# A change to a kernel

A Trainium2 kernel in raw Bass. Each change is traced through the code before it is run; then its result is given, and at the end why.

## The inputs

The reference program's inputs, by name, type and shape:

~~~text
x: float32 [1250, 512]
src: int32 [20000]
dst: int32 [20000]
L0_gnn_W1: float32 [512, 1024]
L0_gnn_att_src1: float32 [4, 256]
L0_gnn_att_dst1: float32 [4, 256]
L0_gnn_b1: float32 [1024]
L0_gnn_W2: float32 [1024, 1024]
L0_gnn_att_src2: float32 [4, 256]
L0_gnn_att_dst2: float32 [4, 256]
L0_gnn_b2: float32 [1024]
L0_gnn_fcW: float32 [1024, 512]
L0_gnn_fcb: float32 [512]
L0_ffn_gate_w: float32 [8, 512]
L0_ffn_gate_b: float32 [8]
L0_ffn_w1: float32 [8, 512, 2048]
L0_ffn_b1: float32 [8, 2048]
L0_ffn_w2: float32 [8, 2048, 512]
L0_ffn_b2: float32 [8, 512]
~~~

## The kernel

This version passes the check below. Parts that the changes do not touch are left out, as marked.

~~~python
import numpy as np
from contextlib import ExitStack
import concourse.bass as bass
from concourse import mybir
from concourse.bass import ds
N, E = 1250, 20000
D, HEADS, HID, C1 = 512, 4, 256, 1024
NE, TOPK, FF = 8, 2, 2048
CAP = int(1.2 * N / NE)
SLOPE, EPS_LN, EPS_SM = 0.2, 1e-5, 1e-16
P = 125
# ... lines 12 to 17 stand in the diff
GC = 4
NG = NCH // GC
# ... lines 20 to 38 stand in the diff
        def sem(name):
            return ctx.enter_context(nc.semaphore(name))
        areaA = sb("areaA", [128, NT * HEADS * HX])
        areaB = sb("areaB", [128, KC * N])
        areaC = sb("areaC", [128, NT * N])
        areaW = sb("areaW", [128, KC * C1])
        def view(area, at, n, d=f32):
            size = {f32: 1, i32: 1}.get(d, 2)
            cols = -(-n // size)
            v = area[:, at:at + cols]
            return (v if d == f32 else v.bitcast(d))[:, 0:n], at + cols
        a = 0
        wideI, a = view(areaA, a, 2 * N - P, bf16)
        iotaN, a = view(areaA, a, N, f16)
# ... lines 53 to 66 left out
        hx = areaA[:, :].rearrange("p (t h c) -> p t h c", t=NT, h=HEADS)
        W1s = areaB[:, 0:KD * C1].rearrange("p (k c) -> p k c", k=KD)
        xnT = areaB[:, KD * C1:KD * C1 + KD * N].rearrange("p (k n) -> p k n", k=KD)
        featT = areaB[:, :].rearrange("p (k n) -> p k n", k=KC)
        CT, _ = view(areaC, 0, NT * N, i16)
        mask, _ = view(areaC, NT * N // 2, NT * N, bf16)
# ... lines 73 to 94 stand in the diff
        cmp2 = cmp2.rearrange("p (t a b) -> p t a b", t=NT, a=NE)
        ohT = ohT.rearrange("p (k n) -> p k n", k=2)
# ... lines 97 to 107 stand in the diff
        work = sb("work", [128, NT * D + 2 * 2 * D])
        att_bc = work[:, 0:2 * C1].rearrange("p (a c) -> p a c", a=2)
        watt = work[:, 2 * C1:4 * C1].rearrange("p (a c) -> p a c", a=2)
        ring = work[:, 0:(4 + RING) * HALF].rearrange("p (r n) -> p r n", r=4 + RING)
        rbc = [[ring[:, 0], ring[:, 1]], [ring[:, 2], ring[:, 3]]]
        pring = ring[:, 4:4 + RING]
        osum = work[:, (4 + RING) * HALF:(4 + RING) * HALF + 5 * HX].rearrange("p (t c) -> p t c", t=5)
        junkb = work[:, (4 + RING) * HALF:(4 + RING) * HALF + N].bitcast(bf16).rearrange("p (b n) -> p b n", b=2)
        x2 = work[:, 0:NT * D].rearrange("p (t d) -> p t d", t=NT)
        identF = sb("identF", [128, 128])
        identB = sb("identB", [128, 128], bf16)
        byhead = sb("byhead", [8, 9 * P + N + 2 * P])
        sel = byhead[0:8, 0:9 * P].rearrange("p (r n) -> p r n", r=9)
# ... lines 121 to 131 stand in the diff
            v, s = view(small, s, n, d)
            return v
        wa = [sm(KD * 8).rearrange("p (k r) -> p k r", k=KD), sm(KC * 8).rearrange("p (k r) -> p k r", k=KC)]
        asd = sm(NT * 8).rearrange("p (t r) -> p t r", t=NT)
        as02 = sm(NT * 4).rearrange("p (t r) -> p t r", t=NT)
        mx = sm(NT * 4).rearrange("p (t r) -> p t r", t=NT)
        mlk = sm(NT * 4).rearrange("p (t r) -> p t r", t=NT)
        rr = sm(NT * 8).rearrange("p (t r) -> p t r", t=NT)
        stat = sm(NT * 6).rearrange("p (t r) -> p t r", t=NT)
        mv = sm(NT * 2).rearrange("p (t r) -> p t r", t=NT)
        sd = sm(NT)
        rstd = sm(NT)
# ... lines 144 to 148 left out
        ones = sm(128)
        gmm = sm(2)
        gdiag = sm(2 * NG).rearrange("p (a g) -> p a g", a=2)
        tlo = sm(1)
        thi = sm(1)
        gup = sm(NG)
        gdn = sm(NG)
# ... lines 156 to 158 left out
        bnd = sm(4)
        tri10 = sm(NT)
        bndI = sm(3 * NT, i32)
        red = sm(NT)
        red2 = sm(NT)
        eiota = sm(NE)
        lowE = sm(NE * NE).rearrange("p (a b) -> p a b", a=NE)
        lowP = sm(P)
# ... lines 167 to 178 stand in the diff
        (l_edge, l_grp, l_x, l_W1, l_att0, l_att1, l_W2, l_fcW, l_v1, l_v2, l_v3, l_fcb, l_gb, l_zero,
         l_outs) = [sem("l_" + n) for n in
                    "edge grp x W1 att0 att1 W2 fcW v1 v2 v3 fcb gb zero outs".split()]
        l_xr = [sem("l_x0"), sem("l_x1")]
        (pool_const, edge_f, grp_f, edge_T, edge_cols, g_bc, g_cols, g_rows, g_ready, v_T, v_cols) = [
            sem(n) for n in ("pool_const edge_f grp_f edge_T edge_cols g_bc g_cols g_rows g_ready v_T v_cols").split()]
        var_eps, std, xn_ready, xn_T, xnT_ready = [sem(n) for n in "var_eps std xn_ready xn_T xnT_ready".split()]
        oh_ready, oh_free, c_done, ctmp_ready, mask_ready, c_T, ct_ready = [
            sem(n) for n in "oh_ready oh_free c_done ctmp_ready mask_ready c_T ct_ready".split()]
        watt_ready, watt_used, wa_ready = [sem(n) for n in "watt_ready watt_used wa_ready".split()]
        rows_mm, rows_ready, cols_T, cols_ready, mbc, m_tile, h_mm, h_ready, r_cols, r_T, rowsR_ready = [
            sem(n) for n in
            "rows_mm rows_ready cols_T cols_ready mbc m_tile h_mm h_ready r_cols r_T rowsR_ready".split()]
        sel_cur, sel_used, side_mm, side_out, low_ready, top_ready, exp_ready, p_ready, p_used, sums, o_dve, \
            o_act, o_norm = [sem(n) for n in
                             "sel_cur sel_used side_mm side_out low_ready top_ready exp_ready p_ready p_used "
                             "sums o_dve o_act o_norm".split()]
        fc_mm, x2b, x2_ready, xr_used = [sem(n) for n in "fc_mm x2b x2_ready xr_used".split()]
        var2, std2, xn2_ready, xn2_T, xn2T_ready, lg_mm, lg_sub, lg_exp = [
            sem(n) for n in "var2 std2 xn2_ready xn2_T xn2T_ready lg_mm lg_sub lg_exp".split()]
        routed, rt_T, rt_rows, cnt_mm, cnt_used, slots_ready, scat = [
            sem(n) for n in "routed rt_T rt_rows cnt_mm cnt_used slots_ready scat".split()]
        w1_in = [sem("w1_in0"), sem("w1_in1")]
        w2_in = [sem("w2_in0"), sem("w2_in1")]
# ... lines 203 to 214 stand in the diff
                self.eng, self.sem, self.n = eng, sm_, 0
            def link(self, ins):
                ins.then_inc(self.sem, 1)
                self.n = self.n + 1
                self.eng.wait_ge(self.sem, self.n)
        block = ctx.enter_context(nc.Block())
        @block.sync
        def _(sp):
# ... lines 223 to 227 left out
            sp.dma_start(vrow, mb1.rearrange("e (m p) -> (e m) p", p=128)).then_inc(l_v1, 16)
            sp.dma_start(vrow2[0:32, :], mb2.rearrange("e (m p) -> (e m) p", p=128)).then_inc(l_v2, 16)
            sp.dma_start(vrow2[32:40, :], b1.rearrange("(m p) -> m p", p=128)).then_inc(l_v2, 16)
            sp.dma_start(vrow2[40:48, :], b2.rearrange("(m p) -> m p", p=128)).then_inc(l_v2, 16)
            sp.dma_start(vrow3[0:NE, :], gate_w).then_inc(l_v3, 16)
            sp.dma_start(gb_bc[0:P, :], gate_b.rearrange("(a e) -> a e", a=1).to_broadcast([P, NE])).then_inc(l_gb, 16)
# ... lines 234 to 240 stand in the diff
            sp.dma_start(fcWs[:, :, :], fcW.rearrange("(k p) c -> p k c", p=128)).then_inc(l_fcW, 16)
            sp.wait_ge(sums, 5 * 2 * 2 * HEADS)
            sp.dma_start(fcb_bc[0:P, :], fcb.rearrange("(a e) -> a e", a=1).to_broadcast([P, D])).then_inc(l_fcb, 16)
            for t in range(NT):
                if t >= 2:
                    sp.wait_ge(xr_used, t - 1)
                sp.dma_start(xring[0:P, t % 2, :], x[P * t:P * t + P, :]).then_inc(l_xr[t % 2], 16)
            w1_v = w1.rearrange("e (k p) c -> e p k c", p=128)
# ... lines 249 to 284 stand in the diff
            g = nc.gpsimd
            st.link(g.memset(identF[:], 0.0))
            st.link(g.affine_select(out=identF[:], in_=identF[:], compare_op=ALU.not_equal, fill=1.0, base=0,
                                    pattern=[[-1, 128]], channel_multiplier=1))
            g.memset(ones[:], 1.0).then_inc(pool_const, 1)
            g.iota(tlo[0:NT, :], pattern=[[0, 1]], base=0, channel_multiplier=P,
                   allow_small_or_imprecise_dtypes=True).then_inc(pool_const, 1)
            g.iota(thi[0:NT, :], pattern=[[0, 1]], base=P - 1, channel_multiplier=P,
                   allow_small_or_imprecise_dtypes=True).then_inc(pool_const, 1)
            g.iota(gup[0:NT, :], pattern=[[1, NG]], base=1, channel_multiplier=0,
                   allow_small_or_imprecise_dtypes=True).then_inc(pool_const, 1)
            g.iota(gdn[0:NT, :], pattern=[[-1, NG]], base=NG, channel_multiplier=0,
                   allow_small_or_imprecise_dtypes=True).then_inc(pool_const, 1)
            g.iota(eiota[:, :], pattern=[[1, NE]], base=0, channel_multiplier=0,
                   allow_small_or_imprecise_dtypes=True).then_inc(pool_const, 1)
            g.iota(iotaN[:, :], pattern=[[1, N]], base=0, channel_multiplier=0,
                   allow_small_or_imprecise_dtypes=True).then_inc(pool_const, 1)
            st.link(g.memset(tri10[0:NT, :], 1.0))
            g.affine_select(out=tri10[0:NT, :], in_=tri10[0:NT, :], compare_op=ALU.is_gt, fill=0.0, base=0,
                            pattern=[[1, NT]], channel_multiplier=-1).then_inc(pool_const, 1)
            g.tensor_copy(identB[:], identF[:]).then_inc(pool_const, 1)
            g.memset(zrow[:, :, :], 0.0).then_inc(zeros_ready, 1)
            st.link(g.memset(wideI[:, :], 0.0))
            g.affine_select(out=wideI[:, :], in_=wideI[:, :], compare_op=ALU.not_equal, fill=1.0, base=N - P,
                            pattern=[[-1, 2 * N - P]], channel_multiplier=1).then_inc(pool_const, 1)
            st.link(g.memset(lowE[:, :, :], 1.0))
            g.affine_select(out=lowE[:, :, :], in_=lowE[:, :, :], compare_op=ALU.is_gt, fill=0.0, base=0,
                            pattern=[[1, NE], [-1, NE]], channel_multiplier=0).then_inc(pool_const, 1)
            st.link(g.memset(lowP[:, :], 1.0))
            g.affine_select(out=lowP[:, :], in_=lowP[:, :], compare_op=ALU.is_gt, fill=0.0, base=0,
                            pattern=[[-1, P]], channel_multiplier=1).then_inc(pool_const, 1)
            st.link(g.memset(sel[:, :, :], 0.0))
            g.affine_select(out=sel[:, :, :], in_=sel[:, :, :], compare_op=ALU.not_equal, fill=1.0, base=0,
                            pattern=[[-1, 9], [0, P]], channel_multiplier=1).then_inc(pool_const, 1)
            for l in range(2):
                av = ((as1, ad1), (as2, ad2))[l]
                if l:
# ... lines 322 to 324 left out
                    g.memset(hx[:, :, :, HID:HX], 1.0).then_inc(pool_const, 1)
                    pool.wait_ge(watt_used, 2 * KD)
# ... lines 327 to 331 left out
                for k in range((KD, KC)[l]):
                    for i in range(2):
# ... lines 334 to 336 left out
                        g.tensor_tensor(out=watt[:, i, :], in0=(W1s, W2s)[l][:, k, :], in1=att_bc[:, i, :],
                                        op=ALU.mult).then_inc(watt_ready, 1)
            def select_heads(l):
                with pool.Fori(0, HEADS + 1) as h:
                    n = h + l * (HEADS + 1)
                    pool.wait_ge(sel_used, n + 1)
                    for i in range(2):
                        ins = g.tensor_copy(selcur[:, i, :], sel[:, ds(h + 4 * i, 1), :].rearrange("p a n -> p (a n)"))
                        ins.then_inc(sel_cur, 1)
            for l in range(2):
                select_heads(l)
            pool.wait_ge(l_fcb, 16)
            pool.wait_ge(side_mm, 2 * SIDES)
            for t in range(NT):
# ... lines 351 to 372 stand in the diff
            def settle():
                act.sem_inc(settled, 1)
            act.wait_ge(var_eps, 1)
            sc.activation(sd[0:P, :], sd[0:P, :], ACT.Sqrt).then_inc(std, 1)
            for t in range(NT):
                act.wait_ge(xn_T, t + 1)
                sc.activation(xnT[:, :, P * t:P * t + P],
                              bank(6 + t % 2, KD * P).rearrange("p (k n) -> p k n", k=KD), ACT.Copy).then_inc(xnT_ready, 1)
            def counts_out(t, par, first):
                act.wait_ge(c_done, t + 1)
                if not first:
                    act.wait_ge(c_T, 3 * t - 3)
                    act.wait_ge(mask_ready, t - 1)
                sc.activation(ctmp[0:P, par, :], PS[0:P, 1536 * par:1536 * par + N], ACT.Copy).then_inc(ctmp_ready, 1)
            def counts_T_out(t, par):
                for q in range(3):
                    b = (4, 4, 2)[q]
                    act.wait_ge(c_T, 3 * t + q + 1)
# ... lines 391 to 397 stand in the diff
            with act.Fori(1, NT // 2) as q:
                for par in range(2):
                    counts_out(q * 2 + par, par, False)
                    counts_T_out(q * 2 + par - 1, 1 - par)
            counts_T_out(NT - 1, 1)
            def layer(l):
                act.wait_ge(rows_mm, l + 1)
                sc.activation(rowsA, PS[0:8, 0:N], ACT.Copy).then_inc(rows_ready, 1)
                for t in range(NT):
                    for c in range(2):
                        n = 2 * NT * l + 2 * t + c
                        act.wait_ge(h_mm, n + 1)
                        if n == 0:
                            act.wait_ge(pool_const, CONST["hx"])
                        sc.activation(hx[0:P, t, 2 * c:2 * c + 2, 0:HID],
                                      bank(6 + c, 512, P).rearrange("p (h n) -> p h n", h=2), ACT.Copy).then_inc(h_ready, 1)
                act.wait_ge(r_T, l + 1)
                for q in range(3):
                    n = (500, 500, 250)[q]
                    sc.activation(rowsR[:, 500 * q:500 * q + n], bank(q, n, 8), ACT.Copy).then_inc(rowsR_ready, 1)
                bcol = vcols[:, 32 + 8 * l:40 + 8 * l]
                def side(n, kind, half, h):
# ... lines 420 to 423 left out
                    else:
                        src_ = PS[:, 2560:2560 + 640].rearrange("p (t n) -> p t n", t=5)[:, :, 0:P]
# ... lines 426 to 430 left out
                def sums_out(b, u, first):
                    if not first:
                        act.wait_ge(side_mm, s0 + 4 * u)
                    for it in (1, 3):
                        act.wait_ge(sums, b * 5 - 4 + it)
                        sc.activation(osum[0:P, it, :], bank(it, HX, P), ACT.Copy).then_inc(o_act, 1)
                def half_body(h, half, first, second=False):
# ... lines 438 to 440 left out
                    for j in range(NT + 1):
                        if j < NT:
# ... lines 443 to 449 left out
                            sc.activation(pring[0:P, j % RING, :], rbc[half][1][0:P, :], ACT.Identity,
                                          bias=as02[0:P, j, ds(h, 1)]).then_inc(low_ready, 1)
# ... lines 452 to 461 left out
                if l == 0:
                    act.wait_ge(watt_used, 2 * (KD + KC))
# ... lines 464 to 475 left out
            for t in range(NT):
                act.wait_ge(var2, t + 1)
                sc.activation(sd[0:P, t:t + 1], sd[0:P, t:t + 1], ACT.Sqrt).then_inc(std2, 1)
                if t >= 1:
                    tokens_T_out = t - 1
                    act.wait_ge(xn2_T, t)
                    sc.activation(xn2T[:, (t - 1) % 2, :, :],
                                  bank(2 + (t - 1) % 2, KD * P).rearrange("p (k n) -> p k n", k=KD),
                                  ACT.Copy).then_inc(xn2T_ready, 1)
            act.wait_ge(xn2_T, NT)
            sc.activation(xn2T[:, (NT - 1) % 2, :, :],
                          bank(2 + (NT - 1) % 2, KD * P).rearrange("p (k n) -> p k n", k=KD),
                          ACT.Copy).then_inc(xn2T_ready, 1)
            act.wait_ge(lg_sub, 1)
            sc.activation(prob[0:P, :, :], prob[0:P, :, :], ACT.Exp).then_inc(lg_exp, 1)
# ... lines 491 to 502 stand in the diff
                    act.wait_ge(xg_T, 2 * e + q + 1)
                    sc.activation(xgT[:, par, 2 * q:2 * q + 2, :],
                                  bank(q, 2 * CAPP).rearrange("p (k n) -> p k n", k=2), ACT.Copy).then_inc(xgT_ready, 1)
                for m in range(FM):
                    act.wait_ge(up_mm, e * FM + m + 1)
                    settle()
                    sc.activation(hT[:, m, :], bank(2 + m % 2, CAPP), ACT.Gelu,
                                  bias=b1cols[:, ds(e * FM + m, 1)]).then_inc(up_ready, 1)
# ... lines 511 to 514 left out
        def _(dve):
# ... lines 516 to 524 left out
            v.tensor_scalar(sd[0:P, :], mv[0:P, :, 1], EPS_LN, None, ALU.add).then_inc(var_eps, 1)
# ... lines 526 to 531 left out
            dve.wait_ge(pool_const, CONST["gdn"])
            v.tensor_scalar(gdiag[0:NG, 0, :], identF[0:NG, 0:NG], gmm[0:NG, 0:1], None, ALU.mult)
            v.tensor_scalar(gdiag[0:NG, 1, :], identF[0:NG, 0:NG], gmm[0:NG, 1:2], None, ALU.mult).then_inc(g_cols, 1)
            dve.wait_ge(std, 1)
            st.link(v.reciprocal(rstd[0:P, :], sd[0:P, :]))
            for t in range(NT):
                v.tensor_scalar(xs[0:P, t, :], xs[0:P, t, :], mv[0:P, t, 0:1], rstd[0:P, t:t + 1],
                                ALU.subtract, ALU.mult).then_inc(xn_ready, 1)
# ... lines 540 to 583 left out
            def att_sums(l, k):
                for i in range(2):
                    dve.wait_ge(watt_ready, 2 * k + i + 1 + 2 * KD * l)
                    v.tensor_reduce(out=wa[l][:, ds(k, 1), 4 * i:4 * i + 4],
                                    in_=watt[:, i, :].rearrange("p (h c) -> p h c", h=HEADS).unsqueeze(1),
                                    axis=AX.X, op=ALU.add).then_inc(watt_used, 1)
# ... lines 590 to 598 left out
            def layer(l):
# ... lines 600 to 639 left out
                def divide(b):
                    dve.wait_ge(o_dve, 3 * b)
                    dve.wait_ge(o_act, 2 * b)
                    v.tensor_scalar(rsum[0:P, 0, :], osum[0:P, :, HID], EPS_SM, None, ALU.add).then_inc(s_eps, 1)
                    dve.wait_ge(s_eps, b)
                    v.reciprocal(rsum[0:P, 1, :], rsum[0:P, 0, :]).then_inc(s_inv, 1)
                    dve.wait_ge(s_inv, b)
                    v.tensor_tensor(out=osum[0:P, :, 0:HID], in0=osum[0:P, :, 0:HID],
                                    in1=rsum[0:P, 1, :].unsqueeze(2).to_broadcast([P, 5, HID]), op=ALU.mult).then_inc(o_norm, 1)
                def half_body(h, half, first, second=False):
                    u = 2 * h + half
                    b = 2 * HEADS * l + u
                    dve.wait_ge(side_out, s0 + (2 if first else 4 if second else 4 * u - 2))
                    for j in range(NT + 1):
                        if j < NT:
                            dve.wait_ge(low_ready, b * NT + j + 1)
                            p = pring[0:P, j % RING, :]
                            v.scalar_tensor_tensor(out=p, in0=rbc[half][0][0:P, :], scalar=asd[0:P, j, ds(h, 1)], in1=p,
                                                   op0=ALU.add, op1=ALU.max).then_inc(top_ready, 1)
# ... lines 659 to 669 left out
                sums_out(2 * HEADS * (l + 1), 2 * HEADS, False)
                divide(2 * HEADS * (l + 1))
            assert NT // 2 - 1 == KD
            for l in range(2):
                layer(l)
# ... lines 675 to 687 stand in the diff
            pr = prob[0:P, :, :]
            def over_tiles(col):
                return col.unsqueeze(1).to_broadcast([P, NT, NE])
            def over_experts(col):
                return col.unsqueeze(2).to_broadcast([P, NT, NE])
            st.link(v.tensor_tensor(out=pr, in0=bank(4, NT * NE, P).rearrange("p (t e) -> p t e", t=NT),
                                    in1=over_tiles(gb_bc[0:P, :]), op=ALU.add))
            st.link(v.tensor_reduce(out=red[0:P, :], in_=pr, axis=AX.X, op=ALU.max))
            v.tensor_tensor(out=pr, in0=pr, in1=over_experts(red[0:P, :]), op=ALU.subtract).then_inc(lg_sub, 1)
# ... lines 697 to 702 left out
            low_ = lowE[0:P, :, :].unsqueeze(1).to_broadcast([P, NT, NE, NE])
            c1v, c2v = cmp1[0:P], cmp2[0:P]
            dve.wait_ge(pool_const, CONST["lowP"])
            v.tensor_tensor(out=c1v, in0=pf, in1=pe_, op=ALU.is_gt)
            st.link(v.tensor_tensor(out=c2v, in0=pf, in1=pe_, op=ALU.is_equal))
            st.link(v.tensor_tensor(out=c2v, in0=c2v, in1=low_, op=ALU.mult))
            st.link(v.tensor_tensor(out=c1v, in0=c1v, in1=c2v, op=ALU.add))
# ... lines 710 to 737 stand in the diff
                v.tensor_scalar(junk[0:P, i % 2, P * t:N], row[:, P * t:N], own, None, ALU.is_gt, ALU.add,
                                accum_out=cnt[0:P, 1, k, t:t + 1])
# ... lines 740 to 785 stand in the diff
            pe.sem_inc(oh_free, GC)
            pe.sem_inc(sel_used, 1)
            pe.wait_ge(pool_const, CONST["ones"])
            def transpose(o, i_, n, k=None):
                return te.transpose(o, i_, identF[0:n, 0:n])
# ... lines 791 to 805 left out
            pe.wait_ge(pool_const, CONST["tri10"])
# ... lines 807 to 821 left out
            pe.wait_ge(pool_const, CONST["wideI"])
# ... lines 823 to 865 left out
            def layer(l):
# ... lines 867 to 930 left out
                def half_body(h, half, first, second=False):
                    u = 2 * h + half
                    b = 2 * HEADS * l + u
                    for j in range(NT):
# ... lines 935 to 948 left out
                        if j in (1, 3):
# ... lines 950 to 953 left out
                            if half == 0 and j == 3:
                                pe.wait_ge(side_mm, n + 1)
                                pe.sem_inc(sel_used, 1)
# ... lines 957 to 969 left out
                pe.sem_inc(sel_used, 1)
                pe.wait_ge(o_norm, 2 * HEADS * (l + 1))
                side(s0 + 8 * HEADS, 2, 1)
                side(s0 + 8 * HEADS + 1, 3, 1)
            for l in range(2):
# ... lines 975 to 1007 stand in the diff
                t, k = i // 2, i % 2
# ... lines 1009 to 1015 stand in the diff
            def expert(e, par, q, first):
                pe.wait_ge(xr_in[par], q * 16 + 16)
                for b in range(2):
                    if not (first and par == 0):
                        pe.wait_ge(xgT_ready, 2 * e - 1 + b)
# ... lines 1021 to 1026 left out
                for m in range(FM):
                    if not (first and par == 0 and m < 2):
                        pe.wait_ge(up_ready, e * FM + m - 1)
# ... lines 1030 to 1033 left out
                pe.wait_ge(w2_in[par], q * 16 + 16)
                for d in range(KD):
                    if not (first and par == 0 and d < 2):
                        pe.wait_ge(y_ready, e * KD + d - 1)
                    for m in range(FM):
                        if d == 0:
                            pe.wait_ge(up_ready, e * FM + m + 1)
# ... lines 1041 to 1046 left out
            def y_rows(e, par, d, first):
                pe.wait_ge(y_ready, e * KD + d + 1)
                if not (first and par == 0 and d < 2):
                    pe.wait_ge(er_ready, e * KD + d - 1)
# ... lines 1051 to 1073 left out
~~~

## The check

Each version is built for the chip and then run in the instruction-level simulator with its race detector on. The run must end, and the outputs must be finite and agree with the reference within bounds. A version can fail by a data race, a semaphore race, a deadlock, NaN or inf, wrong values, a read of memory that it has not written, or a refusal by the build. The simulator fills memory that was never written with NaN and refuses most reads of bytes that still belong to an earlier tile.

## Change 1, to the kernel above

~~~diff
--- before.py
+++ after.py
@@ -12,6 +12,7 @@
 NT = N // P
 HALF = 5 * P
 HX = HID + 1
+FCB = (0, 1, 5)
 CE = 125
 NCH = E // CE
 CR = NCH // 2
@@ -20,19 +21,23 @@
 CAPP = 188
 TS = CAPP // 2
 SLOTS = NE * CAPP
+ROW = D + 4
+PARTS = 3 * NE
+BIG = 2.0 ** 64
+BATCHES = ((0, 5), (5, 8), (8, NT))
 NO_SLOT = SLOTS
 FM = FF // 128
 KD = D // 128
 KC = C1 // 128
 MASKED = -1e30
 RING = 5
+SMALL = 1700
 SIDES = 8 * HEADS + 2
 def program(nc, x, src, dst, W1, as1, ad1, b1, W2, as2, ad2, b2, fcW, fcb,
             gate_w, gate_b, w1, mb1, w2, mb2, out):
     dt, ALU, ACT, AX = mybir.dt, mybir.AluOpType, mybir.ActivationFunctionType, mybir.AxisListType
     f32, bf16, f16, i32, i16 = dt.float32, dt.bfloat16, dt.float16, dt.int32, dt.int16
-    xg = nc.dram_tensor("xg", [SLOTS, D], f32, kind="Internal").ap()
-    eo = nc.dram_tensor("eo", [SLOTS + 1, D], f32, kind="Internal").ap()
+    xg = nc.dram_tensor("xg", [SLOTS, ROW], f32, kind="Internal").ap()
     with ExitStack() as ctx:
         def sb(name, shape, d=f32):
             return ctx.enter_context(nc.sbuf_tensor(name, shape, d))
@@ -73,22 +78,26 @@
         CT = CT.rearrange("p (t n) -> p t n", t=NT)
         mask = mask.rearrange("p (t n) -> p t n", t=NT)
         a = 0
-        xn2, a = view(areaC, a, NT * D)
+        xn2, a = view(areaC, a, NT * ROW)
         xn2 = xn2.rearrange("p (t d) -> p t d", t=NT)
         xn2T, a = view(areaC, a, 2 * KD * P)
         xn2T = xn2T.rearrange("p (b k n) -> p b k n", b=2, k=KD)
         fcb_bc, a = view(areaC, a, D)
         cmp1, a = view(areaC, a, NT * NE * NE)
         cmp2, a = view(areaC, a, NT * NE * NE)
-        wmT, a = view(areaC, a, N)
-        ohT, a = view(areaC, a, 2 * N)
+        wmT, a = view(areaC, a, N, bf16)
+        ohT, a = view(areaC, a, 2 * N, bf16)
         prob, a = view(areaC, a, NT * NE)
         wm, a = view(areaC, a, NT * NE)
         rank8, a = view(areaC, a, NT * NE)
-        oh2, a = view(areaC, a, 2 * NT * NE)
+        oh2, a = view(areaC, a, 2 * NT * PARTS)
+        wm3, a = view(areaC, a, NT * PARTS)
+        part, a = view(areaC, a, NT * NE, bf16)
         cnt, a = view(areaC, a, 3 * 2 * NT)
         prob, wm, rank8 = [v.rearrange("p (t e) -> p t e", t=NT) for v in (prob, wm, rank8)]
-        oh2 = oh2.rearrange("p (k t e) -> p k t e", k=2, t=NT)
+        part = part.rearrange("p (t e) -> p t e", t=NT)
+        oh2 = oh2.rearrange("p (k t a e) -> p k t a e", k=2, t=NT, a=3)
+        wm3 = wm3.rearrange("p (t a e) -> p t a e", t=NT, a=3)
         cnt = cnt.rearrange("p (a k t) -> p a k t", a=3, k=2)
         assert a <= NT * N
         cmp1 = cmp1.rearrange("p (t a b) -> p t a b", t=NT, a=NE)
@@ -97,11 +106,9 @@
         xs = areaW[:, 0:NT * D].rearrange("p (t d) -> p t d", t=NT)
         W2s = areaW[:, :].rearrange("p (k c) -> p k c", k=KC)
         fcWs = areaW[:, 0:KC * D].rearrange("p (k c) -> p k c", k=KC)
-        junk = areaW[:, KC * D:KC * D + 2 * N].rearrange("p (b n) -> p b n", b=2)
-        junk2 = areaW[:, KC * D + 2 * N:KC * D + 2 * N + 2 * P].rearrange("p (b n) -> p b n", b=2)
         WSZ = KD * FF
         w1s = [v[:, 0:WSZ].rearrange("p (k c) -> p k c", k=KD) for v in (areaA, areaB)]
-        w2s = [v[:, 0:WSZ].rearrange("p (k c) -> p k c", k=FM) for v in (areaC, areaW)]
+        w2s = [v[:, 0:WSZ].rearrange("p (k c) -> p k c", k=FM) for v in (areaW, areaC)]
         hT = areaC[:, WSZ:WSZ + FM * CAPP].rearrange("p (m n) -> p m n", m=FM)
         xring = areaA[:, WSZ:WSZ + 2 * D].rearrange("p (b d) -> p b d", b=2)
         xgT = areaB[:, WSZ:WSZ + 2 * KD * CAPP].rearrange("p (b k n) -> p b k n", b=2, k=KD)
@@ -121,11 +128,12 @@
         rowsA = byhead[0:8, 9 * P:9 * P + N]
         rowsR = rowsA
         selcur = byhead[0:8, 9 * P + N:].rearrange("p (r n) -> p r n", r=2)
-        xr = areaA[:, WSZ:WSZ + 2 * 2 * D].rearrange("p (b t d) -> p b t d", b=2, t=2)
+        xr = areaA[:, WSZ:WSZ + 2 * 2 * ROW].rearrange("p (b t d) -> p b t d", b=2, t=2)
         er = work[:, NT * D:NT * D + 2 * 2 * D].rearrange("p (b t d) -> p b t d", b=2, t=2)
         yT = areaC[:, WSZ + FM * CAPP:WSZ + FM * CAPP + 2 * CAPP].rearrange("p (b n) -> p b n", b=2)
-        grow = areaW[:, 0:8 * D].rearrange("p (b d) -> p b d", b=8)
-        small = sb("small", [128, 1620])
+        junk = work[:, NT * D:NT * D + N].bitcast(bf16).rearrange("p (b n) -> p b n", b=2)
+        junk2 = work[:, NT * D + N:NT * D + N + P].bitcast(bf16).rearrange("p (b n) -> p b n", b=2)
+        small = sb("small", [128, SMALL])
         s = 0
         def sm(n, d=f32):
             nonlocal s
@@ -167,12 +175,15 @@
         g2 = sm(2 * NT).rearrange("p (k t) -> p k t", k=2)
         e2 = sm(2 * NT).rearrange("p (k t) -> p k t", k=2)
         keep = sm(2 * NT).rearrange("p (k t) -> p k t", k=2)
+        g2big = sm(2 * NT).rearrange("p (k t) -> p k t", k=2)
+        idxI = sm(4, i32).rearrange("p (b t) -> p b t", b=2)
+        gate = sm(8).rearrange("p (b t) -> p b t", b=4)
         slotI = sm(2 * NT, i32).rearrange("p (k t) -> p k t", k=2)
-        assert s <= 1620, s
+        assert s <= SMALL, s
         vrow = areaA[:, 9400:9400 + 128]
         vrow2 = areaA[:, 9528:9528 + 128]
         vrow3 = areaA[:, 9656:9656 + D]
-        zrow = areaC[:, 0:12 * D].rearrange("p (t d) -> p t d", t=12)
+        zrow = areaC[:, 0:12 * ROW].rearrange("p (t d) -> p t d", t=12)
         PS = ctx.enter_context(nc.psum_tensor("PS", [128, 8 * 512], f32))
         def bank(b, n=512, p=128, at=0):
             return PS[0:p, 512 * b + at:512 * b + at + n]
@@ -203,12 +214,13 @@
         xr_in = [sem("xr_in0"), sem("xr_in1")]
         xg_T, xgT_ready, up_mm, up_ready, dn_mm, y_ready, y_T, er_ready = [
             sem(n) for n in "xg_T xgT_ready up_mm up_ready dn_mm y_ready y_T er_ready".split()]
-        er_out = [sem("er_out0"), sem("er_out1")]
-        fetched = [sem(f"fetched{i}") for i in range(4)]
-        sum_ready, s_eps, s_inv = sem("sum_ready"), sem("s_eps"), sem("s_inv")
+        er_out = sem("er_out")
+        er_in = [sem("er_in0"), sem("er_in1")]
+        er_zero, idx_ready, meta_step, gate_ready, s_eps, s_inv = [
+            sem(n) for n in "er_zero idx_ready meta_step gate_ready s_eps s_inv".split()]
         settled = sem("settled")
         zeros_ready = sem("zeros_ready")
-        CONST = {n: i + 1 for i, n in enumerate("ones tlo thi gup gdn eiota iotaN tri10 identB wideI lowE lowP sel hx".split())}
+        CONST = {n: i + 1 for i, n in enumerate("ones tlo thi gup gdn eiota iotaN tri10 identB wideI lowE lowP sel hx number".split())}
         dve_step, act_step, pool_step = sem("dve_step"), sem("act_step"), sem("pool_step")
         class Steps:
             def __init__(self, eng, sm_):
@@ -234,7 +246,6 @@
             sp.wait_ge(zeros_ready, 1)
             sp.dma_start(xg[0:12 * 124, :].rearrange("(p t) d -> p t d", t=12), zrow[0:124, :, :]).then_inc(l_zero, 16)
             sp.dma_start(xg[12 * 124:SLOTS, :], zrow[0:SLOTS - 12 * 124, 0, :]).then_inc(l_zero, 16)
-            sp.dma_start(eo[SLOTS:SLOTS + 1, :], zrow[0:1, 0, :]).then_inc(l_zero, 16)
             sp.wait_ge(xn_T, NT)
             sp.dma_start(W2s[:, :, :], W2.rearrange("(k p) c -> p k c", p=128)).then_inc(l_W2, 16)
             sp.wait_ge(h_mm, 2 * 2 * NT)
@@ -249,36 +260,28 @@
             w2_v = w2.rearrange("e (k p) c -> e p k c", p=128)
             sp.dma_start(w1s[0][:, :, :], w1_v[0]).then_inc(w1_in[0], 16)
             sp.wait_ge(fc_mm, NT)
+            sp.dma_start(w2s[0][:, :, :], w2_v[0]).then_inc(w2_in[0], 16)
             sp.dma_start(w1s[1][:, :, :], w1_v[1]).then_inc(w1_in[1], 16)
-            sp.wait_ge(cnt_used, 2 * NT)
-            sp.dma_start(w2s[1][:, :, :], w2_v[1]).then_inc(w2_in[1], 16)
+            for t in range(NT):
+                sp.wait_ge(var2, t + 1)
+                sp.dma_start(out[P * t:P * t + P, :], x2[0:P, t, :]).then_inc(l_outs, 16)
             sp.wait_ge(scat, 16 * 2 * NT)
-            sp.dma_start(w2s[0][:, :, :], w2_v[0]).then_inc(w2_in[0], 16)
             def load_rows(e, par):
                 sp.dma_start(xr[0:TS, par, :, :],
                              xg[ds(e * CAPP, CAPP), :].rearrange("(t p) d -> p t d", p=TS)).then_inc(xr_in[par], 16)
-            def store_rows(e, par):
-                sp.wait_ge(er_ready, 4 * e + 4)
-                sp.dma_start(eo[ds(e * CAPP, CAPP), :].rearrange("(t p) d -> p t d", p=TS),
-                             er[0:TS, par, :, :]).then_inc(er_out[par], 16)
             load_rows(0, 0)
             load_rows(1, 1)
+            sp.dma_start(w2s[1][:, :, :], w2_v[1]).then_inc(w2_in[1], 16)
             with sp.Fori(0, NE // 2 - 1) as q:
                 for par in range(2):
                     e = q * 2 + par
                     sp.wait_ge(xg_T, 2 * e + 2)
+                    sp.wait_ge(gate_ready, e + 1)
                     load_rows(e + 2, par)
                     sp.wait_ge(up_mm, FM * e + FM)
                     sp.dma_start(w1s[par][:, :, :], w1_v[ds(e + 2, 1)].rearrange("a p k c -> p (a k) c")).then_inc(w1_in[par], 16)
                     sp.wait_ge(dn_mm, 4 * e + 4)
                     sp.dma_start(w2s[par][:, :, :], w2_v[ds(e + 2, 1)].rearrange("a p k c -> p (a k) c")).then_inc(w2_in[par], 16)
-                    store_rows(e, par)
-            for e in (NE - 2, NE - 1):
-                store_rows(e, e % 2)
-            for t in range(NT):
-                sp.wait_ge(sum_ready, t + 1)
-                sp.dma_start(out[P * t:P * t + P, :], x2[0:P, t, :]).then_inc(l_outs, 16)
-            sp.wait_ge(l_outs, 16 * NT)
         @block.gpsimd
         def _(pool):
             st = Steps(pool, pool_step)
@@ -351,22 +354,38 @@
                 pool.wait_ge(l_xr[t % 2], 16 * (t // 2 + 1))
                 g.tensor_tensor(out=x2[0:P, t, :], in0=xring[0:P, t % 2, :], in1=fcb_bc[0:P, :],
                                 op=ALU.add).then_inc(xr_used, 1)
-            pool.wait_ge(l_zero, 48)
-            pool.wait_ge(slots_ready, 1)
-            for t in range(NT):
-                for k in range(2):
-                    g.indirect_dma_start(out=xg, out_offset=bass.IndirectOffsetOnAxis(ap=slotI[0:P, k, t:t + 1], axis=0),
-                                         in_=xn2[0:P, t, :], in_offset=None,
-                                         bounds_check=SLOTS - 1, oob_is_err=False).then_inc(scat, 16)
-            pool.wait_ge(er_out[0], 16 * NE // 2)
-            pool.wait_ge(er_out[1], 16 * NE // 2)
-            for i in range(2 * NT):
-                t, k = i // 2, i % 2
-                if i >= 4:
-                    pool.wait_ge(sum_ready, (i - 4) // 2 + 1)
-                g.indirect_dma_start(out=grow[0:P, i % 4, :], out_offset=None, in_=eo,
-                                     in_offset=bass.IndirectOffsetOnAxis(ap=slotI[0:P, k, t:t + 1], axis=0),
-                                     bounds_check=SLOTS, oob_is_err=False).then_inc(fetched[i % 4], 16)
+            g.iota(xn2[0:P, :, D:D + 1], pattern=[[-P, NT], [0, 1]], base=N, channel_multiplier=-1,
+                   allow_small_or_imprecise_dtypes=True).then_inc(pool_const, 1)
+            pool.wait_ge(l_zero, 32)
+            for n, (t0, t1) in enumerate(BATCHES):
+                pool.wait_ge(slots_ready, n + 1)
+                for t in range(t0, t1):
+                    for k in range(2):
+                        g.indirect_dma_start(out=xg, out_offset=bass.IndirectOffsetOnAxis(ap=slotI[0:P, k, t:t + 1], axis=0),
+                                             in_=xn2[0:P, t, :], in_offset=None,
+                                             bounds_check=SLOTS - 1, oob_is_err=False).then_inc(scat, 16)
+            g.memset(er[0:TS, :, :, :], 0.0).then_inc(er_zero, 1)
+            pool.wait_ge(er_zero, 1)
+            pool.wait_ge(l_outs, 16 * NT)
+            def add_rows(e, par, first):
+                pool.wait_ge(idx_ready, e + 1)
+                if not first:
+                    pool.wait_ge(er_out, e * 32)
+                for t in range(2):
+                    g.indirect_dma_start(out=er[0:TS, par, t, :], out_offset=None, in_=out,
+                                         in_offset=bass.IndirectOffsetOnAxis(ap=idxI[0:TS, par, t:t + 1], axis=0),
+                                         bounds_check=N - 1, oob_is_err=False).then_inc(er_in[par], 16)
+                pool.wait_ge(er_ready, e * KD + KD)
+                for t in range(2):
+                    g.indirect_dma_start(out=out, out_offset=bass.IndirectOffsetOnAxis(ap=idxI[0:TS, par, t:t + 1], axis=0),
+                                         in_=er[0:TS, par, t, :], in_offset=None,
+                                         bounds_check=N - 1, oob_is_err=False).then_inc(er_out, 16)
+            add_rows(0, 0, True)
+            add_rows(1, 1, False)
+            with pool.Fori(1, NE // 2) as q:
+                for par in range(2):
+                    add_rows(q * 2 + par, par, False)
+            pool.wait_ge(er_out, 32 * NE)
         @block.scalar
         def _(act):
             sc = nc.scalar
@@ -391,7 +410,7 @@
                     sc.activation(CT[0:P, 4 * q:4 * q + b, ds(t * P, P)],
                                   bank(6 + q % 2, b * P, P).rearrange("p (b n) -> p b n", b=b),
                                   ACT.Copy).then_inc(ct_ready, 1)
-            act.wait_ge(l_zero, 48)
+            act.wait_ge(l_zero, 32)
             counts_out(0, 0, True)
             counts_out(1, 1, True)
             counts_T_out(0, 0)
@@ -491,12 +510,12 @@
             act.wait_ge(rt_T, 1)
             for q in range(3):
                 n = (500, 500, 250)[q]
-                sc.activation(wmT[0:8, 500 * q:500 * q + n], bank(q, n, 8), ACT.Copy).then_inc(rt_rows, 1)
+                sc.activation(wmT[0:PARTS, 500 * q:500 * q + n], bank(q, n, PARTS), ACT.Copy).then_inc(rt_rows, 1)
             for k in range(2):
                 act.wait_ge(rt_T, 2 + k)
                 for q in range(3):
                     n = (500, 500, 250)[q]
-                    sc.activation(ohT[0:8, k, 500 * q:500 * q + n], bank(3 * (1 - k) + q, n, 8),
+                    sc.activation(ohT[0:PARTS, k, 500 * q:500 * q + n], bank(3 * (1 - k) + q, n, PARTS),
                                   ACT.Copy).then_inc(rt_rows, 1)
             def expert(e, par):
                 for q in range(2):
@@ -675,13 +694,13 @@
             for t in range(NT):
                 dve.wait_ge(fc_mm, t + 1)
                 dve.wait_ge(xr_used, t + 1)
-                st.link(v.tensor_tensor(out=x2[0:P, t, :], in0=bank(t % 2, D, P), in1=x2[0:P, t, :], op=ALU.add))
+                st.link(v.tensor_tensor(out=x2[0:P, t, :], in0=bank(FCB[t % 3], D, P), in1=x2[0:P, t, :], op=ALU.add))
                 st.link(v.bn_stats(out=stat[0:P, t, :], in_=x2[0:P, t, :]))
                 st.link(v.bn_aggr(out=mv[0:P, t, :], in_=stat[0:P, t, :]))
                 v.tensor_scalar(sd[0:P, t:t + 1], mv[0:P, t, 1:2], EPS_LN, None, ALU.add).then_inc(var2, 1)
                 dve.wait_ge(std2, t + 1)
                 st.link(v.reciprocal(rstd[0:P, t:t + 1], sd[0:P, t:t + 1]))
-                v.tensor_scalar(xn2[0:P, t, :], x2[0:P, t, :], mv[0:P, t, 0:1], rstd[0:P, t:t + 1],
+                v.tensor_scalar(xn2[0:P, t, 0:D], x2[0:P, t, :], mv[0:P, t, 0:1], rstd[0:P, t:t + 1],
                                 ALU.subtract, ALU.mult).then_inc(xn2_ready, 1)
             dve.wait_ge(lg_mm, NT)
             dve.wait_ge(l_gb, 16)
@@ -710,28 +729,49 @@
             rk = rank8[0:P, :, :]
             st.link(v.tensor_reduce(out=rk, in_=c1v, axis=AX.X, op=ALU.add))
             for k in range(2):
-                v.tensor_scalar(oh2[0:P, k, :, :], rk, float(k), None, ALU.is_equal)
+                v.tensor_scalar(oh2[0:P, k, :, :, :], rk.unsqueeze(2).to_broadcast([P, NT, 3, NE]), float(k), None, ALU.is_equal)
             st.link(v.tensor_scalar(rk, rk, float(TOPK), None, ALU.is_lt))
-            st.link(v.tensor_tensor(out=wm[0:P, :, :], in0=pr, in1=rk, op=ALU.mult))
+            w_, pt = wm[0:P, :, :], part[0:P, :, :]
+            st.link(v.tensor_tensor(out=w_, in0=pr, in1=rk, op=ALU.mult))
             st.link(v.tensor_scalar(rk, rk, -1.0, None, ALU.add))
-            v.tensor_tensor(out=wm[0:P, :, :], in0=wm[0:P, :, :], in1=rk, op=ALU.add).then_inc(routed, 1)
+            st.link(v.tensor_tensor(out=w_, in0=w_, in1=rk, op=ALU.add))
+            st.link(v.tensor_scalar(w_, w_, BIG, None, ALU.mult))
+            for k in range(2):
+                st.link(v.tensor_copy(pt, w_))
+                v.tensor_copy(wm3[0:P, :, k, :], pt)
+                st.link(v.tensor_tensor(out=w_, in0=w_, in1=pt, op=ALU.subtract))
+            v.tensor_copy(wm3[0:P, :, 2, :], w_).then_inc(routed, 1)
             for k in range(2):
                 tmp = cmp1[0:P, :, 0, :] if k == 0 else cmp1[0:P, :, 1, :]
                 tmp2 = cmp2[0:P, :, 0, :] if k == 0 else cmp2[0:P, :, 1, :]
-                v.tensor_tensor(out=tmp, in0=oh2[0:P, k, :, :], in1=pr, op=ALU.mult)
-                st.link(v.tensor_tensor(out=tmp2, in0=oh2[0:P, k, :, :], in1=over_tiles(eiota[0:P, :]), op=ALU.mult))
+                v.tensor_tensor(out=tmp, in0=oh2[0:P, k, :, 0, :], in1=pr, op=ALU.mult)
+                st.link(v.tensor_tensor(out=tmp2, in0=oh2[0:P, k, :, 0, :], in1=over_tiles(eiota[0:P, :]), op=ALU.mult))
                 v.tensor_reduce(out=g2[0:P, k, :], in_=tmp, axis=AX.X, op=ALU.add)
                 st.link(v.tensor_reduce(out=e2[0:P, k, :], in_=tmp2, axis=AX.X, op=ALU.add))
-            v.memset(cnt[0:P, :, :, :], 0.0).then_inc(dve_step, 1)
-            st.n = st.n + 1
-            dve.wait_ge(dve_step, st.n)
+            v.tensor_scalar(g2big[0:P, :, :], g2[0:P, :, :], BIG, None, ALU.mult)
+            dve.wait_ge(pool_const, CONST["number"])
+            v.tensor_copy(xn2[0:P, :, D + 1], g2[0:P, 0, :])
+            v.tensor_copy(xn2[0:P, :, D + 2], g2[0:P, 1, :])
+            v.tensor_copy(xn2[0:P, :, D + 3], e2[0:P, 0, :])
+            def slots(t0, t1):
+                dve.wait_ge(cnt_used, 2 * t1)
+                c = [cnt[0:P, a_, :, t0:t1] for a_ in range(3)]
+                kp, ee = keep[0:P, :, t0:t1], e2[0:P, :, t0:t1]
+                st.link(v.tensor_tensor(out=c[0], in0=c[0], in1=c[1], op=ALU.add))
+                st.link(v.tensor_tensor(out=c[0], in0=c[0], in1=c[2], op=ALU.add))
+                v.tensor_scalar(kp, c[0], float(CAP), None, ALU.is_lt)
+                st.link(v.tensor_scalar(ee, ee, float(CAPP), float(-NO_SLOT), ALU.mult, ALU.add))
+                st.link(v.tensor_tensor(out=c[0], in0=c[0], in1=ee, op=ALU.add))
+                st.link(v.tensor_tensor(out=c[0], in0=c[0], in1=kp, op=ALU.mult))
+                v.tensor_scalar(slotI[0:P, :, t0:t1], c[0], float(NO_SLOT), None, ALU.add).then_inc(slots_ready, 1)
+            st.link(v.memset(cnt[0:P, :, :, :], 0.0))
             for i in range(2 * NT):
                 t, k = i // 2, i % 2
                 if i >= 2:
                     dve.wait_ge(cnt_used, i - 1)
                 dve.wait_ge(cnt_mm, i + 1)
                 row = PS[0:P, 1536 * (i % 2):1536 * (i % 2) + N]
-                own = g2[0:P, k, t:t + 1]
+                own = g2big[0:P, k, t:t + 1]
                 if t:
                     v.tensor_scalar(junk[0:P, i % 2, 0:P * t], row[:, 0:P * t], own, None, ALU.is_ge, ALU.add,
                                     accum_out=cnt[0:P, 0, k, t:t + 1])
@@ -740,46 +780,46 @@
                 v.scalar_tensor_tensor(out=junk2[0:P, i % 2, :], in0=row[:, P * t:P * t + P], scalar=own, in1=lowP[0:P, :],
                                        op0=ALU.is_equal, op1=ALU.mult,
                                        accum_out=cnt[0:P, 2, k, t:t + 1]).then_inc(cnt_used, 1)
-            dve.wait_ge(cnt_used, 2 * NT)
-            c = [cnt[0:P, a_, :, :] for a_ in range(3)]
-            st.link(v.tensor_tensor(out=c[0], in0=c[0], in1=c[1], op=ALU.add))
-            st.link(v.tensor_tensor(out=c[0], in0=c[0], in1=c[2], op=ALU.add))
-            kp = keep[0:P, :, :]
-            v.tensor_scalar(kp, c[0], float(CAP), None, ALU.is_lt)
-            st.link(v.tensor_scalar(e2[0:P, :, :], e2[0:P, :, :], float(CAPP), float(-NO_SLOT), ALU.mult, ALU.add))
-            st.link(v.tensor_tensor(out=c[0], in0=c[0], in1=e2[0:P, :, :], op=ALU.add))
-            st.link(v.tensor_tensor(out=c[0], in0=c[0], in1=kp, op=ALU.mult))
-            v.tensor_scalar(slotI[0:P, :, :], c[0], float(NO_SLOT), None, ALU.add).then_inc(slots_ready, 1)
+                if (t + 1) in [t1 for _, t1 in BATCHES] and k == 1:
+                    slots(*BATCHES[[t1 for _, t1 in BATCHES].index(t + 1)])
             def expert(e, par, q, first):
-                if not first:
-                    dve.wait_ge(er_out[par], q * 16)
+                dve.wait_ge(xr_in[par], q * 16 + 16)
+                last = xr[0:TS, par, :, :]
+                v.tensor_scalar(idxI[0:TS, par, :], last[:, :, D], -1.0, float(N), ALU.mult, ALU.add).then_inc(idx_ready, 1)
+                v.tensor_scalar(gate[0:TS, 2, :], last[:, :, D + 3], eiota[0:TS, ds(e, 1)], None,
+                                ALU.is_equal).then_inc(meta_step, 1)
+                dve.wait_ge(meta_step, 3 * e + 1)
+                v.tensor_scalar(gate[0:TS, 3, :], gate[0:TS, 2, :], 0.0, None, ALU.is_equal)
+                v.tensor_tensor(out=gate[0:TS, 2, :], in0=gate[0:TS, 2, :], in1=last[:, :, D + 1], op=ALU.mult).then_inc(meta_step, 1)
+                dve.wait_ge(meta_step, 3 * e + 2)
+                v.tensor_tensor(out=gate[0:TS, 3, :], in0=gate[0:TS, 3, :], in1=last[:, :, D + 2], op=ALU.mult).then_inc(meta_step, 1)
+                dve.wait_ge(meta_step, 3 * e + 3)
+                v.tensor_tensor(out=gate[0:TS, par, :], in0=gate[0:TS, 2, :], in1=gate[0:TS, 3, :],
+                                op=ALU.add).then_inc(gate_ready, 1)
                 for d in range(KD):
                     dve.wait_ge(dn_mm, e * KD + d + 1)
                     if not (first and par == 0 and d < 2):
                         dve.wait_ge(y_T, e * KD + d - 1)
                     v.tensor_scalar(yT[:, d % 2, :], bank(4 + d % 2, CAPP), vcols[:, ds(e * KD + d, 1)], None,
                                     ALU.add).then_inc(y_ready, 1)
+                    if d == 1:
+                        dve.wait_ge(gate_ready, e + 1)
+                        dve.wait_ge(er_in[par], q * 32 + 32)
                     if d >= 1:
                         rows_out(e, par, d - 1)
                 rows_out(e, par, KD - 1)
             def rows_out(e, par, d):
                 dve.wait_ge(y_T, e * KD + d + 1)
-                v.tensor_copy(er[0:TS, par, :, 128 * d:128 * d + 128],
-                              bank(6 + d % 2, 256, TS).rearrange("p (t n) -> p t n", t=2)).then_inc(er_ready, 1)
+                for t in range(2):
+                    o = er[0:TS, par, t, 128 * d:128 * d + 128]
+                    ins = v.scalar_tensor_tensor(out=o, in0=bank(6 + d % 2, 128, TS, 128 * t), scalar=gate[0:TS, par, t:t + 1],
+                                                 in1=o, op0=ALU.mult, op1=ALU.add)
+                ins.then_inc(er_ready, 1)
             expert(0, 0, 0, True)
             expert(1, 1, 0, True)
             with dve.Fori(1, NE // 2) as q:
                 for par in range(2):
                     expert(q * 2 + par, par, q, False)
-            for i in range(2 * NT):
-                t, k = i // 2, i % 2
-                dve.wait_ge(fetched[i % 4], 16 * (i // 4 + 1))
-                ins = v.scalar_tensor_tensor(out=x2[0:P, t, :], in0=grow[0:P, i % 4, :], scalar=g2[0:P, k, t:t + 1],
-                                             in1=x2[0:P, t, :], op0=ALU.mult, op1=ALU.add)
-                if k == 0:
-                    st.link(ins)
-                else:
-                    ins.then_inc(sum_ready, 1)
         @block.tensor
         def _(pe):
             te = nc.tensor
@@ -975,33 +1015,39 @@
                 layer(l)
             pe.wait_ge(side_out, 2 * SIDES)
             pe.wait_ge(l_fcW, 16)
-            def logits(t):
+            def tokens_T(t):
                 pe.wait_ge(xn2_ready, t + 1)
                 if t >= 2:
                     pe.wait_ge(xn2T_ready, t - 1)
                 for k in range(KD):
                     ins = transpose(bank(2 + t % 2, P, 128, P * k), xn2[0:P, t, 128 * k:128 * k + 128], P)
                 ins.then_inc(xn2_T, 1)
+            def logits(t):
                 pe.wait_ge(xn2T_ready, t + 1)
                 for k in range(KD):
                     ins = te.matmul(bank(4, NE, P, NE * t), xn2T[:, t % 2, k, :], gwT[:, k, :], start=k == 0, stop=k == KD - 1)
                 ins.then_inc(lg_mm, 1)
             for t in range(NT):
+                if t >= 3:
+                    pe.wait_ge(var2, t - 2)
+                for k in range(KC):
+                    ins = te.matmul(bank(FCB[t % 3], D, P), featT[:, k, P * t:P * t + P], fcWs[:, k, :], start=k == 0, stop=k == KC - 1)
+                ins.then_inc(fc_mm, 1)
                 if t >= 2:
-                    pe.wait_ge(var2, t - 1)
-                for k in range(KC):
-                    ins = te.matmul(bank(t % 2, D, P), featT[:, k, P * t:P * t + P], fcWs[:, k, :], start=k == 0, stop=k == KC - 1)
-                ins.then_inc(fc_mm, 1)
-                if t:
-                    logits(t - 1)
+                    logits(t - 2)
+                if t >= 1:
+                    tokens_T(t - 1)
+            tokens_T(NT - 1)
+            logits(NT - 2)
             logits(NT - 1)
             pe.wait_ge(routed, 1)
             for k in range(3):
-                src_ = wm[0:P, :, :] if k == 0 else oh2[0:P, k - 1, :, :]
+                src_ = wm3[0:P] if k == 0 else oh2[0:P, k - 1]
                 if k == 2:
                     pe.wait_ge(rt_rows, 3)
                 for t in range(NT):
-                    ins = transpose(bank(3 * (k % 2) + t // 4, P, 8, P * (t % 4)), src_[:, t, :], P)
+                    ins = transpose(bank(3 * (k % 2) + t // 4, P, PARTS, P * (t % 4)),
+                                    src_[:, t, :, :].rearrange("p a e -> p (a e)"), P)
                 ins.then_inc(rt_T, 1)
             pe.wait_ge(rt_rows, 9)
             for i in range(2 * NT):
@@ -1009,7 +1055,7 @@
                 if i >= 2:
                     pe.wait_ge(cnt_used, i - 1)
                 for c, (a0, a1) in enumerate(COLS):
-                    ins = te.matmul(bank(3 * (i % 2) + c, a1 - a0, P), ohT[0:8, k, P * t:P * t + P], wmT[0:8, a0:a1],
+                    ins = te.matmul(bank(3 * (i % 2) + c, a1 - a0, P), ohT[0:PARTS, k, P * t:P * t + P], wmT[0:PARTS, a0:a1],
                                     start=True, stop=True)
                 ins.then_inc(cnt_mm, 1)
             pe.wait_ge(cnt_used, 2 * NT)
~~~

### Trace

1. Hunks, in order.
- Constants: FCB, ROW=516, PARTS=24, BIG, BATCHES, SMALL=1700; `eo` dropped, `xg` rows widened.
- areaC views: wider `xn2`, bf16 `wmT`/`ohT`, three-part `oh2`, new `wm3`, `part`.
- areaW/work: `w2s` swaps to (areaW, areaC); `junk`, `junk2` move into `work`; `grow` goes.
- `xr` widened; `g2big`, `idxI`, `gate` added; `zrow` is 12*ROW.
- Semaphores: single `er_out`, `er_in[2]`, `er_zero`, `idx_ready`, `meta_step`, `gate_ready`; a "number" constant.
- SP: early output stores, reordered weight loads, no `store_rows`.
- Pool: iota, batched scatters, memset of `er`, `add_rows`.
- ACT: `l_zero` 32, PARTS rows.
- DVE: three bank slots, split into parts, batched `slots`, gate arithmetic, gated accumulation into `er`.
- PE: `tokens_T` split from `logits`, bf16 count matmuls.

2. Space. areaC: 5160, +1000=6160, +512=6672, +640+640=7952, +625=8577, +1250=9827, +240=10067, +480=10547, +240=10787, +40=10827, +60=10887, below 12500. `xr` ends at 8192+2064=10256 of areaA's 10280. `junk` and `junk2` end at 5120+1250+125=6495 of `work`'s 7168. `small` grows by 20+4+8=32, within 1652 at most. SBUF columns: 10280+10000+12500+8192+7168+128+64+2625+1700=52657, or 210628 bytes, against about 208 KiB usable as the Trainium skill's SBUF page gives it. It fits by about 2,200 bytes.

3. Zero rows. `zrow` covers areaC columns 0..6192; `mask` starts at 6250, and CT, which it overlaps, is written by ACT only after `act.wait_ge(l_zero, 32)`. Two DMAs give 32. 1488+16 rows cover all of `xg`, column D included.

4. areaW. Does `w2s[0]` overwrite something live? It follows `sp.wait_ge(fc_mm, NT)`, after the last read of `fcWs`; `junk` has left that area. `w2s[1]` in areaC waits `scat` 320, reached only after `slots_ready` 3, which follows all count matmuls and DVE reads. `hT` writes follow PE's `xr_in` wait, hence the same point.

5. FC loop. Order: fc0, fc1, tokens_T(0), fc2, logits(0), tokens_T(1), fc3. fc3 reuses bank 0 and waits `var2`>=1, after DVE's linked read. Bank 5 is first used at t=2, after `side_out, 2 * SIDES`. Could ACT overwrite `xn2T` under logits? For tile u it waits `xn2_T`>=u+1, and tokens_T(u) is issued after logits(u-1) in the loop, and tokens_T(9) after logits(7); slot u%2 was last read by logits(u-2). MATMULs finish in program order by the TensorE page, so that is closed. ACT's `var2`>=3 at t=2 needs fc2, which precedes tokens_T(1): no cycle.

6. Parts. `w_` times 2^64 is split into bf16 high and middle, plus a remainder of at most about 8 significant bits, so the last cast is exact. One-hots are repeated thrice, K=24, both operands bf16, fp32 PSUM. The three parts add back exactly, so `is_equal` against `g2big` holds. Transposes write PS[0:24], banks 0-2, then 3-5, then 0-2 after `rt_rows` 3; 3+6=9 agrees with the final wait. Logits in bank 4 were read before `routed`.

7. Metadata columns. The iota writes N-(p+125t) into column D: 1250 for token 0, 1 for token 1249. Its increment is the fifteenth after "hx", matching CONST. It runs after `l_fcb` (SP waited all 80 sums) and `side_mm`, so CT and mask are dead. DVE fills D+1..D+3 after waiting 15 and before `slots` alters `e2`. The scatters wait `slots_ready`, so the iota and DVE writes both precede them.

8. Batches. After i=9 `slots(0,5)` waits `cnt_used` 10; after 15 it waits 16; after 19 it waits 20. Each chain of dependent operations uses `st.link`; `kp` is unlinked, yet two linked instructions on the same engine follow before its use. `slots_ready` reaches 1, 2, 3, and Pool waits those values.

9. `er` against `junk`, which share columns: Pool's memset follows `slots_ready` 3, which DVE raises after its own `cnt_used` 20. The earlier `osum` readers precede `fc_mm`. Gathers wait `er_zero` 1, and DVE sees `er` only through `er_in`, so rows skipped by the bounds check hold zero or an older finite value.

10. `out` round trip. SP stores tile t after `var2` t+1, which follows the linked write of `x2`; no later write of `x2` remains. Pool waits `l_outs` 160. Expert 1 waits `er_out` 32, expert 5 waits 160, expert 7 waits 224, each the full sum of all DMAs issued so far, so no partial count can pass. `er_in[par]` at q=0 needs 32, q=3 needs 128: four experts of 32 each. The last Pool wait is 256 = 32*8, so the kernel ends after all stores.

11. `idxI` reuse: is DVE's write for expert e ordered after Pool's scatter of e-2 has read it? No direct wait exists. In expert e-1, DVE waits `er_in` of e-1, whose gather Pool issues after `er_out`>=(e-1)*32, covering e-2. Closed for e=2 (through e=1's 32) and for e=7 (through e=6's 192).

12. `xr` reuse: SP waits `xg_T` 2e+2 and `gate_ready` e+1 before `load_rows(e + 2, par)`. `gate_ready` comes after all metadata reads in DVE order, and the loop loads experts 2..7.

13. Gates. `meta_step` goes up three per expert; waits 3e+1..3e+3 agree. `gate[3]` is formed before the in-place `gate[2]` product in a strict FIFO engine, and its consumer waits an increment that follows it. A row of expert e takes D+1 if D+3 equals e, else D+2: correct for both choices. Empty slots give index 1250, beyond `bounds_check=N - 1`.

14. `rows_out` takes one PSUM input and one SBUF input, legal on VectorE; `er_ready` rises once per d, on the second instruction, keeping PE's `e * KD + d - 1` valid. Cycle check at expert 1: its gather needs expert 0's scatters, which need `er_ready` 4, raised before DVE enters expert 1. At d=1 DVE blocks for `er_in` with only y_ready owed to PE already posted. No cycle.

15. Removed waits: `fetched`, `sum_ready` and DVE's `er_out` guarded removed buffers or are replaced by steps 10 and 11. Two concurrent scatters to `out` per expert name different tokens, since each token holds one slot per expert. PE's omitted lines for the `xr` transposes cannot be judged.

16. Weighing: no fault followed from the printed lines. The riskiest access is the in-place add through `out`, closed by `pool.wait_ge(er_out, e * 32)`, with the `idxI` rewrite closed by `dve.wait_ge(er_in[par], q * 32 + 32)` in the expert before. The forecast is a pass.

Verdict before the run: it passes the check (chance of passing: 85 in 100).

### Result

The version failed with a data race.

~~~text
RaceCondition: Single-core race (core 0)
WRITE(areaC) without proper synchronization with prior op READ(areaC) which is DVE instruction #1148, but this WRITE is only synchronized with DVE instructions through #1146.
Prior Instruction I-4025 : DVE TensorScalarPtr out=[dt.float32@areaC_set+10307:[[12500, 125], [1, 240]]] in=[dt.float32@areaC_set+9987:[[12500, 125], [8, 10], [0, 3], [1, 8]], 1] op0=AluOpType.is_equal reverse0=False op1=AluOpType.bypass reverse1=False apply_transpose=False is_tensor_scalar_addr=False is_scalar_tensor_tensor=False is_tensor_tensor_scan=False negate_second_output=False 
Current Instruction I-4026 : DVE TensorScalarPtr out=[dt.float32@areaC_set+9987:[[12500, 125], [1, 80]]] in=[dt.float32@areaC_set+9987:[[12500, 125], [1, 80]], 2] op0=AluOpType.is_lt reverse0=False op1=AluOpType.bypass reverse1=False apply_transpose=False is_tensor_scalar_addr=False is_scalar_tensor_tensor=False is_tensor_tensor_scan=False negate_second_output=False  update:S[dve_step]++1
~~~

## Trying a fix

The message pairs two neighbouring DVE instructions. The prior one, I-4025, is the `k == 1` one-hot write into `oh2`; it is numbered #1148 and reads `rk` at 9987. The current one, I-4026, is `st.link(v.tensor_scalar(rk, rk, float(TOPK), None, ALU.is_lt))`, which rewrites those 80 columns while synchronized only through #1146. Change 1 turned the read into `rk.unsqueeze(2).to_broadcast([P, NT, 3, NE])`, pattern `[8, 10], [0, 3], [1, 8]`: 240 reads of 80 values, written over by a run of 80. The write at position 8 meets a value that the reader first needs at position 24. Before, both patterns likely ran alike over the 80. A repair can complete the one-hot reads before the rewrite; linking the writes of `oh2` does so and keeps the three-part layout. The `gate` rewrite keeps equal patterns; the other printed rewrites follow a link.

~~~diff
--- before.py
+++ after.py
@@ -730,5 +730,5 @@
             st.link(v.tensor_reduce(out=rk, in_=c1v, axis=AX.X, op=ALU.add))
             for k in range(2):
-                v.tensor_scalar(oh2[0:P, k, :, :, :], rk.unsqueeze(2).to_broadcast([P, NT, 3, NE]), float(k), None, ALU.is_equal)
+                st.link(v.tensor_scalar(oh2[0:P, k, :, :, :], rk.unsqueeze(2).to_broadcast([P, NT, 3, NE]), float(k), None, ALU.is_equal))
             st.link(v.tensor_scalar(rk, rk, float(TOPK), None, ALU.is_lt))
             w_, pt = wm[0:P, :, :], part[0:P, :, :]
~~~

Each one-hot write now raises `dve_step` and DVE waits for that count, so both broadcast reads of `rk` are complete before `is_lt` overwrites it. `st.n` advances with the two added links in unrolled code, so later counts still agree, and no memory is added. The remaining risk is a second fault hidden behind this stop: the unlinked in-place product in `gate[2]`, or the round trip through `out`. Neither showed a fault in the printed lines. Chance of passing: 80 in 100.

The patched version passed the check.

The run confirms that ordering the one-hot reads before the `rk` rewrite is enough for the check; the patched version was not run on a chip. The patch cures the fault with one link more than needed: the link at k=1 covers k=0. "the other printed rewrites follow a link" is too wide: the `gate[0:TS, 3, :]` product follows a `meta_step` wait, and `junk` a `cnt_used` wait. The in-place `gate[0:TS, 2, :]` product could get a wait too.

## Why change 1 failed

The deciding rule, from the message, is that the rewrite needs synchronization through the read just before it, not only through an earlier link. Before the change that read had no link either; its walk over the same elements in the same order as the write likely protected it, though the message does not state such an allowance. Harm on a chip is unclear: the Trainium skill's VectorE page measures stale same-engine reads after writes, not this write after read.

The trace in hindsight. No step visited the decisive pair. Step 6 looked at the repeated one-hots for exactness and at the transposes, and step 8 checked links only inside `slots`. The diff showed an unlinked reader that gained a broadcast, directly followed by an in-place write of the same view.

Step 13 met a similar pair in `gate` and closed it with "a strict FIFO engine". That reason is too weak: queue order is not completion, and the VectorE page says that its pipeline flush is not a data-visibility fence. The pair stays in the patched version, which passes, likely because its read and rewrite have equal patterns.

The recounted numbers hold: areaC 10887, SBUF 210628 bytes, slack about 2,200 bytes, `er_out` 256. Step 16 ranked the round trip through `out` first, where the counts did close. Its "no fault followed from the printed lines" was false: both instructions of the pair are printed in the diff.

To carry over. When a VectorE read gains a broadcast or a different walk, check whether the next VectorE instruction overwrites that source, and look for a wait between the two; the engine's in-order queue does not by itself satisfy this checker.
